# A change to a kernel

A Trainium2 kernel in raw Bass. Each change is traced through the code before it is run; then its result is given, and at the end why.

## The inputs

The reference program's inputs, by name, type and shape:

~~~text
L0_attn_x: float32 [2, 512, 256]
L0_attn_w_qkv: float32 [768, 256]
L0_attn_w_out: float32 [256, 256]
L0_ffn_Wg: float32 [16, 256]
L0_ffn_W1: float32 [16, 176, 256]
L0_ffn_W3: float32 [16, 176, 256]
L0_ffn_W2: float32 [16, 256, 176]
L0_ffn_Ws1: float32 [352, 256]
L0_ffn_Ws3: float32 [352, 256]
L0_ffn_Ws2: float32 [256, 352]
L0_c: float32 [2, 256]
L0_wmod: float32 [256, 1536]
L1_attn_Wq: float32 [256, 256]
L1_attn_bq: float32 [256]
L1_attn_Wk: float32 [16, 256]
L1_attn_bk: float32 [16]
L1_attn_Wv: float32 [16, 256]
L1_attn_bv: float32 [16]
L1_attn_Wo: float32 [256, 256]
L1_attn_bo: float32 [256]
L1_ffn_w12: float32 [8, 256, 256]
L1_ffn_w3: float32 [8, 256, 128]
L1_ffn_router_w: float32 [8, 256]
L1_ffn_expert_bias: float32 [8]
L1_ffn_sw1: float32 [1024, 256]
L1_ffn_sw2: float32 [1024, 256]
L1_ffn_sw3: float32 [256, 1024]
L1_c: float32 [2, 256]
L1_wmod: float32 [256, 1536]
~~~

## The kernel

This version passes the check below. Parts that the changes do not touch are left out, as marked.

~~~python
from contextlib import ExitStack
import numpy as np
import concourse.bass as bass
from concourse import mybir
F32 = mybir.dt.float32
F32R = mybir.dt.float32r
I32 = mybir.dt.int32
ACT = mybir.ActivationFunctionType
ALU = mybir.AluOpType
X = mybir.AxisListType.X
P = 128
B, S, D = 2, 512, 256
KC = D // P
NT = S // P
H, DH = 16, 16
UNITS = B * H
WIN = 64
KEYS0 = P + WIN
NEG = -2.0 ** 100
EPS = 1e-5
SCALE = DH ** -0.5
VW = 2 * DH
OC = H * VW // P
ROWS = 4 * DH
ROWSM = ROWS + 2
MAX_BANK = [4, 6]
Y_BANK = [0, 2]
LOGIT_BANK = 5
GATE_BANK = [6, 5]
SLOTS = 4
QUADS = UNITS // SLOTS
BQ = QUADS // B
# ... lines 33 to 37 left out
O_BANK = [6, 7]
SPAN0 = NT * KEYS0
EXPERTS = [16, 8]
INTER = [176, 128]
SHARED = [352, 1024]
SHT = [-(-n // P) for n in SHARED]
TILES = [SHT[l] + EXPERTS[l] * INTER[l] // P for l in range(2)]
GR = 16
EG = P // GR
HALVES = [n // EG for n in EXPERTS]
TW = 2 * D + D
SELK = 32
EARLY = 2
EU = 2 * EARLY
CONSTS = 35
RSQRT_MAGIC = float(0x5F3759DF)
def build(nc, io, out):
    ctx = ExitStack()
    with ctx:
        def sb(name, shape, dt=F32):
            return ctx.enter_context(nc.sbuf_tensor(name, shape, dt))
        def sem(name):
            return ctx.enter_context(nc.semaphore(name))
        PS = ctx.enter_context(nc.psum_tensor("PS", [P, 8, 512], F32))
        q_scr = [nc.dram_tensor(f"q{l}_scr", [UNITS, ROWSM, S], F32, kind="Internal").ap() for l in range(2)]
        k0_scr = nc.dram_tensor("k0_scr", [UNITS, 2, DH, S], F32, kind="Internal").ap()
        k1_scr = nc.dram_tensor("k1_scr", [B, 2, DH, S], F32, kind="Internal").ap()
        x = sb("x", [P, B, NT, D])
        ident = sb("ident", [P, P])
        identR = sb("identR", [P, P], F32R)
        maskR = sb("maskR", [P, 5 * KEYS0 + 3 * P], F32R)
        mask0 = [maskR[:, 0:2 * KEYS0], maskR[:, KEYS0:3 * KEYS0]]
        mask0T = maskR[:, 3 * KEYS0:5 * KEYS0]
        mask1 = maskR[:, 5 * KEYS0:5 * KEYS0 + 2 * P]
        mask1T = maskR[:, 5 * KEYS0 + 2 * P:]
        headmask = sb("headmask", [P, H])
        zeroR = sb("zeroR", [P, P], F32R)
        tri = sb("tri", [P, 16, 16])
        ct = sb("ct", [P, 2, KC, B])
# ... lines 77 to 116 left out
        V = sb("V", [P, NT, UNITS, DH])
# ... lines 118 to 162 left out
        mod_ps = sem("mod_ps")
        modT_taken = sem("modT_taken")
        gate_taken = sem("gate_taken")
# ... lines 166 to 176 left out
        qlo = sem("qlo")
        v_taken = sem("v_taken")
        v1_taken = sem("v1_taken")
        q0F_ready = sem("q0F_ready")
        qF_ready = sem("qF_ready")
        scr0_written = [sem(f"scr0_written{m}") for m in range(4)]
        scr1_written = sem("scr1_written")
# ... lines 184 to 207 left out
        SPANS = [[(2, TILES[0] // 2)], [(2, SHT[1] // 2), (SHT[1] // 2, TILES[1] // 2)]]
        def routed(l, p, s):
            return 2 * p + s >= SHT[l]
        block = ctx.enter_context(nc.Block())
        def store_maxima(eng, l, b):
            for part, done in ((0, "mhi"), (1, "mlo")):
                eng.wait_ge(at[l][done], b + 1)
                eng.dma_start(q_scr[l][b * H:(b + 1) * H, ROWS + part, :].rearrange("u (t q) -> u t q", q=P),
                              mxT[part][:, b, :].bitcast(F32)).then_inc(at[l][f"mw{b}"], 16)
        @block.sync
        def _(sp):
            def load(name, dst, src):
                sp.dma_start(dst, src).then_inc(loaded[name], 16)
# ... lines 221 to 241 left out
            for n, (name, w) in enumerate((("wout0", OC), ("wq1", KC), ("wout1", OC))):
                if n:
                    sp.wait_ge(split, n)
                else:
                    sp.wait_ge(wqkv_ready, 1)
                load(name, w_flat[:, 0:w, :], io[name].rearrange("k p n -> p k n"))
            for b in range(B):
                for i, m in enumerate(ORDER0[b]):
                    u = b * H + 8 * (m % 2)
                    for part, done in ((0, qhi), (1, qlo)):
                        sp.wait_ge(done, 4 * b + i + 1)
                        src = qkR[part][:, m, :].bitcast(F32)
                        if m >= 2:
                            sp.dma_start(k0_scr[u:u + 8, part, :, :], src).then_inc(scr0_written[m], 16)
                        else:
                            for row in (2 * part, 2 * part + 1):
                                sp.dma_start(q_scr[0][u:u + 8, row * DH:(row + 1) * DH, :], src)\
                                    .then_inc(scr0_written[m], 16)
            def load_keys_major(l, u):
                s = u % SLOTS
                if u >= SLOTS:
                    sp.wait_ge(at[l]["st"], u - 3)
                sp.dma_start(qk[s][0:ROWSM, 0:S].bitcast(F32), q_scr[l][u, :, :]).then_inc(at[l][f"qk{s}"], 16)
                if l == 0:
                    rows = k0_scr[u, :, :, :].rearrange("r d t -> (r d) t")
                    for half in range(2):
                        sp.dma_start(qk[s][half * ROWS // 2:(half + 1) * ROWS // 2, S + WIN:].bitcast(F32), rows)\
                            .then_inc(at[l][f"qk{s}"], 16)
            def load_attention(l):
                for b in range(B):
                    sp.wait_ge(at[l][f"mw{b}"], 16 * 2)
                    for u in range(b * H, (b + 1) * H):
                        load_keys_major(l, u)
# ... lines 275 to 279 left out
            def load_ffn(l, p, s, i):
                if not (isinstance(p, int) and p == 0):
                    sp.wait_ge(ff[l]["split"], 2 * p + s - 1)
                sp.dma_start(fw[s][:, :], io[f"ffn{l}"][bass.ds(i, 1), :, :].rearrange("a p n -> (a p) n"))\
                    .then_inc(ff[l][f"w{s}"], 16)
            def load_ffn_all(l):
                for s in range(2):
                    load_ffn(l, 0, s, s)
                with sp.Fori(1, TILES[l] // 2) as p:
                    for s in range(2):
                        load_ffn(l, p, s, 2 * p + s)
                if TILES[l] % 2:
                    load_ffn(l, TILES[l] // 2, 0, TILES[l] - 1)
# ... lines 293 to 319 left out
        def _(pool):
            order = [0]
            def then(ins):
                order[0] += 1
                ins.then_inc(pool_order, 1)
                pool.wait_ge(pool_order, order[0])
            for tile in [cparts[:, :, :, :], V1[:, :, :, :], zeroR[:, :].bitcast(F32), k1[:, :, :].bitcast(F32)] \
                    + [t[:, :].bitcast(F32) for t in qk] + [t[:, :, :] for t in Vs]:
                nc.gpsimd.memset(tile, 0.0).then_inc(consts, 1)
# ... lines 329 to 331 left out
            for to, (start, end) in ((0, (0, 2)), (2, (1, 3)), (4, (2, 5))):
                nc.gpsimd.tensor_copy(maskR[:, to * KEYS0:(to + end - start) * KEYS0],
                                      mask_raw[:, start * KEYS0:end * KEYS0]).then_inc(consts, 1)
            pool.wait_ge(loaded["csel"], 16)
# ... lines 336 to 349 left out
            def ge(s, value):
                if not (isinstance(value, int) and value <= 0):
                    pool.wait_ge(s, value)
            def take_values(g):
                if g >= 2:
                    pool.wait_ge(at[0]["o"], g - 1)
                for s in range(SLOTS):
                    nc.gpsimd.tensor_tensor(Vs[SLOTS * (g % 2) + s][:, :, 0:DH], V[:, :, SLOTS * g + s, :],
                                            zeroR[:, 0:NT * DH].bitcast(F32).rearrange("p (t d) -> p t d", d=DH), ALU.add)\
                        .then_inc(at[0]["vs"], 1)
            def out_low(l, g):
                pool.wait_ge(at[l]["oh"], g + 1)
                b, c = g // BQ, g % BQ
                nc.gpsimd.tensor_tensor(oT[b][1][:, c, :], oN, oT[b][0][:, c, :].bitcast(F32), ALU.subtract)\
                    .then_inc(at[l]["ol"], 1)
            def attention(l):
                if l == 0:
                    pool.wait_ge(v_taken, 2 * B)
                    take_values(0)
                for g in range(QUADS):
                    if l == 0 and g + 1 < QUADS:
                        take_values(g + 1)
                    out_low(l, g)
            def weights_low(l, i, s):
                f = ff[l]
                if isinstance(i, int) and i < 2:
                    pool.wait_ge(f[f"w{s}"], 16)
                    pool.wait_ge(f["hi_w"], i + 1)
                else:
                    pool.wait_ge(f["hi_w"], i + 1)
                nc.gpsimd.tensor_tensor(fwR[s][1], fw[s][:, :], fwR[s][0].bitcast(F32), ALU.subtract)\
                    .then_inc(f["split"], 1)
            def early_unit(l, u, b):
                f = ff[l]
                pool.wait_ge(f["hi"], u + 1)
                nc.gpsimd.tensor_tensor(hidR[b][1], hid[b], hidR[b][0].bitcast(F32), ALU.subtract)\
                    .then_inc(f["early_lo"], 1)
            for l in range(2):
# ... lines 388 to 397 left out
                if TILES[l] % 2:
                    weights_low(l, TILES[l] - 1, 0)
        @block.tensor
        def _(pe):
            def ge(s, value):
                if not (isinstance(value, int) and value <= 0):
                    pe.wait_ge(s, value)
            PASSES = ((0, 0), (0, 1), (1, 0))
            def product(dst, left, right, chunks, **flags):
                n, total = 0, chunks * len(PASSES)
                for c in range(chunks):
                    for a, b in PASSES:
                        ins = nc.tensor.matmul(dst, left(a, c), right(b, c), start=n == 0, stop=n == total - 1)
                        n += 1
                return ins
            def shifts(l, j, bank):
                col = (0, 1, 3, 4)[j // 2] * D + (j % 2) * P
                for k in range(KC):
                    ins = nc.tensor.matmul(PS[:, bank, (l * 8 + j) * B:(l * 8 + j + 1) * B], wmod[l][:, k, col:col + P],
                                           sc[:, l, k, :], start=k == 0, stop=k == KC - 1)
                return ins
# ... lines 419 to 423 left out
            def shifts_rest0():
                pe.wait_ge(loaded["wmod0b"], 16)
                pe.wait_ge(v_taken, 2 * B)
                for j in range(4, 8):
                    ins = shifts(0, j, LOGIT_BANK)
                ins.then_inc(mod_ps, 1)
            def shifts1():
                pe.wait_ge(loaded["wmod1"], 16)
                for j in range(8):
                    ins = shifts(1, j, 7)
                ins.then_inc(mod_ps, 1)
            def gates(l):
                pe.wait_ge(scb_done, l + 1)
                if l == 0:
                    pe.wait_ge(loaded["wmod0b"], 16)
                    pe.wait_ge(v_taken, 2 * B)
                for g in range(2):
                    for b in range(B):
                        col = (2, 5)[g] * D
                        for k in range(KC):
                            ins = nc.tensor.matmul(PS[:, GATE_BANK[l] + g, b * D:(b + 1) * D],
                                                   scb[:, k * B + b, :],
                                                   wmod[l][:, k, col:col + D], start=k == 0, stop=k == KC - 1)
                ins.then_inc(mod_ps, 1)
            def norm_transposes(n):
                for b in range(B):
                    pe.wait_ge(xn_ready[b], n + 1)
                    if n == 0:
                        pe.wait_ge(loaded["ident"], 16)
                    if n == 2 and b == 0:
                        pe.wait_ge(gate_taken, 4)
                    if b == 1 and n < 3:
                        pe.wait_ge((modT_taken, modT_taken, shifts1_taken)[n], (1, 2, 1)[n])
                    for c in range(KC):
                        for t in range(NT):
                            ins = nc.tensor.transpose(PS[:, 4 + 2 * b + c, t * P:(t + 1) * P],
                                                      xnb[b][:, t, c * P:(c + 1) * P], ident[:, :])
                    ins.then_inc(xt_ready, 1)
            norm_transposes(0)
            BANK0 = ((0, 1, 2, 3, 4, 5), (5, 6, 7, 5, 6, 7))
            def project0(b, m):
                if m == 0:
                    pe.wait_ge(hl_ready, 2 * b + 2)
                    pe.wait_ge(wqkv_ready, 1)
                if b and m == 0:
                    pe.wait_ge(v_taken, 2)
                if b and m >= 3:
                    pe.wait_ge(q0F_ready, m - 2)
                bank = BANK0[b][m]
                if m < 4:
                    product(PS[:, bank, :], lambda a, c: wqkv[a][:, c, m * P:(m + 1) * P],
                            lambda a, c: hR[a][:, c, b, :], KC).then_inc(proj, 1)
                    return
                for j in range(2):
                    t = 2 * (m - 4) + j
                    ins = product(PS[:, bank, j * D:(j + 1) * D], lambda a, c: hR[a][:, c, b, t * P:(t + 1) * P],
                                  lambda a, c: wqkv[a][:, c, 2 * D:3 * D], KC)
                ins.then_inc(proj, 1)
            BANKS1 = ((0, 1, 2, 3), (7, 6, 7, 6))
            def project1(b, m):
                if m == 0:
                    pe.wait_ge(hl_ready, 2 * (4 + b) + 2)
                    if b == 0:
                        pe.wait_ge(x_new, 2 * B * 2)
                        pe.wait_ge(loaded["wkv1"], 16)
                        pe.wait_ge(split, 2)
                if b and m >= 2:
                    pe.wait_ge(qF_ready, 3 + m - 1)
                bank = BANKS1[b][m]
                if m < 2:
                    ins = product(PS[:, bank, :], lambda a, c: wq1[a][:, c, m * P:(m + 1) * P],
                                  lambda a, c: hR[a][:, c, b, :], KC)
                elif m == 2:
                    for c in range(KC):
                        ins = nc.tensor.matmul(PS[:, bank, :], wkv1[:, c, 0:P], hF[:, c, b, :],
                                               start=c == 0, stop=c == KC - 1)
                else:
                    for t in range(NT):
                        for c in range(KC):
                            ins = nc.tensor.matmul(PS[:, bank, t * DH:(t + 1) * DH], hF[:, c, b, t * P:(t + 1) * P],
                                                   wkv1[:, c, P:], start=c == 0, stop=c == KC - 1)
                ins.then_inc(proj, 1)
            def scores(l, g, s, b):
                a = at[l]
                u = 4 * g + s
                ge(a["qm"], u + 1)
                if l == 0:
                    k = qkR[0][:, bass.ds(2 + (g - BQ * b) // 2, 1), :].rearrange("p m t -> p (m t)")
                    for t in range(NT):
                        bank, col = 2 * (s % 2) + t // 2, (t % 2) * KEYS0
                        if t % 2 == 0:
                            ge(a["mxd"], 2 * (u - 2) + t // 2 + 1)
                            nc.tensor.matmul(PS[:, bank, 0:2 * KEYS0], identR[:, :], mask0[t // 2], start=True, stop=True)
                        before = WIN * (t > 0)
                        ins = nc.tensor.matmul(PS[:, bank, col + WIN - before:col + KEYS0], qm[s][:, t * P:(t + 1) * P],
                                               k[:, t * P - before:(t + 1) * P], start=False, stop=True,
                                               skip_group_check=True)
                        if t % 2:
                            ins.then_inc(a["s"], 1)
                    return
                ge(a["mxd"], 3 * (u - 1))
                for qt in range(NT):
                    bank, col = BANK1[qt]
                    bank += 3 * (s % 2)
                    diagonal = WIDTH1[qt] - qt * P
                    nc.tensor.matmul(PS[:, bank, col:col + WIDTH1[qt]], qm[s][:, qt * P:(qt + 1) * P],
                                     qkR[0][:, 2, 0:WIDTH1[qt]], start=True, stop=True)
                    ins = nc.tensor.matmul(PS[:, bank, col + qt * P:col + WIDTH1[qt]], identR[:, :],
                                           mask1[:, 0:diagonal], start=False, stop=True, skip_group_check=True)
                    if qt:
                        ins.then_inc(a["s"], 1)
            def max_rows(l, b):
                a = at[l]
                pe.wait_ge(a["mxd"], (2, 3)[l] * H * (b + 1))
                if b:
                    pe.wait_ge(a["mlo"], 1)
                nc.tensor.transpose(PS[0:H * NT, MAX_BANK[l], 0:P], nmx[:, b * H * NT:(b + 1) * H * NT], ident[:, :])\
                    .then_inc(a["mt"], 1)
            def maxima_pass(l, beside):
                pe.wait_ge(consts, CONSTS)
                if l == 0:
                    pe.wait_ge(qlo, 4)
                else:
                    pe.wait_ge(v1_taken, 1)
                for b in range(B):
                    pe.wait_ge(qhi, (4, 6)[b] if l == 0 else 4 * B + 3 * (b + 1))
                    for s in range(SLOTS):
                        scores(l, BQ * b, s, b)
                        for work in beside[b][s]:
                            work()
                    if b:
                        if l:
                            pe.wait_ge(v1_taken, 2)
                        max_rows(l, 0)
                        if l == 0:
                            pe.wait_ge(qhi, 4 * B)
                    with pe.Fori(BQ * b + 1, BQ * (b + 1)) as g:
                        for s in range(SLOTS):
                            scores(l, g, s, b)
                max_rows(l, 1)
            def keys_major(l, u):
                a = at[l]
                s, b = u % SLOTS, u // H
                pe.wait_ge(a[f"qk{s}"], (48, 16)[l] * (u // SLOTS + 1))
                if u >= 2:
                    pe.wait_ge(a["p"], u - 1)
                if l == 0:
                    for kb in range(NT):
                        bank, col = 2 * (s % 2) + kb // 2, (kb % 2) * KEYS0
                        if kb % 2 == 0:
                            nc.tensor.matmul(PS[:, bank, 0:2 * KEYS0], identR[:, :], mask0T, start=True, stop=True)
                        ins = nc.tensor.matmul(PS[:, bank, col:col + KEYS0], qk[s][:, S + WIN + kb * P:S + WIN + (kb + 1) * P],
                                               qk[s][:, kb * P:kb * P + KEYS0], start=False, stop=True,
                                               skip_group_check=True)
                    ins.then_inc(a["st"], 1)
                    return
                for kb in ORDER1:
                    n = (NT - kb) * P
                    bank, col = 3 * (s % 2) + START1[kb] // S, START1[kb] % S
                    nc.tensor.matmul(PS[:, bank, col:col + n], k1[:, b, kb * P:(kb + 1) * P], qk[s][:, kb * P:S],
                                     start=True, stop=True)
                    ins = nc.tensor.matmul(PS[:, bank, col:col + P], identR[:, :], mask1T, start=False, stop=True,
                                           skip_group_check=True)
                ins.then_inc(a["st"], 1)
            def values(l, g):
                a = at[l]
                if g >= 2:
                    pe.wait_ge(a["oe"], g - 1)
                if l == 0:
                    pe.wait_ge(a["vs"], SLOTS * (g + 1))
                pe.wait_ge(a["p"], SLOTS * (g + 1))
                for kb in range(NT):
                    for s in range(SLOTS):
                        slot = SLOTS * (g % 2) + s
                        if l == 0:
                            col, n = kb * KEYS0, min(KEYS0, S - kb * P)
                            v = Vs[slot][:, kb, :]
                        else:
                            col, n = START1[kb], S - kb * P
                            v = V1[:, kb, g // BQ, :]
                        ins = nc.tensor.matmul(PS[s * VW:(s + 1) * VW, O_BANK[g % 2], kb * P:kb * P + n], v,
                                               probs[l][slot][:, col:col + n],
                                               start=kb == 0, stop=kb == NT - 1, skip_group_check=True,
                                               tile_position=(0, s * VW))
                ins.then_inc(a["o"], 1)
            def project_out(l, b, chunks, first, tiles=range(NT)):
                for t in tiles:
                    dst = PS[:, Y_BANK[b] + t // 2, (t % 2) * D:(t % 2 + 1) * D]
                    for c in chunks:
                        for i, (a, w) in enumerate(PASSES):
                            start = first and c == chunks[0] and i == 0
                            ins = nc.tensor.matmul(dst, oT[b][a][:, c, t * P:(t + 1) * P], wout[l][w][:, c, :],
                                                   start=start, stop=c == OC - 1 and i == len(PASSES) - 1,
                                                   skip_group_check=not first)
                    if t % 2 and chunks[-1] == OC - 1:
                        ins.then_inc(y_ps, 1)
            def values_pass(l):
                for s in range(2):
                    keys_major(l, s)
                if l == 0:
                    shifts_rest0()
                    gates(0)
                pe.wait_ge(at[l]["mlo"], B)
                if l == 0:
                    pe.wait_ge(gate_taken, 2)
                for s in range(2, SLOTS):
                    keys_major(l, s)
                for g in range(1, QUADS):
                    keys_major(l, SLOTS * g)
                    keys_major(l, SLOTS * g + 1)
                    values(l, g - 1)
                    keys_major(l, SLOTS * g + 2)
                    keys_major(l, SLOTS * g + 3)
                values(l, QUADS - 1)
                pe.wait_ge(split, (1, 3)[l])
                pe.wait_ge(at[l]["ol"], BQ)
                project_out(l, 0, range(OC), True, (0,))
            def next0(*ms):
                return [lambda m=m: project0(1, m) for m in ms]
            for m in range(6):
                project0(0, m)
            maxima_pass(0, ([next0(m) for m in range(4)], [next0(4), [], next0(5), []]))
            values_pass(0)
            def out_projection(l):
                zero(*range(Y_BANK[1], Y_BANK[1] + 2))
                project_out(l, 0, range(OC), True, range(1, NT))
                pe.wait_ge(at[l]["ol"], QUADS - 1)
                project_out(l, 1, range(OC - 1), False)
                pe.wait_ge(at[l]["ol"], QUADS)
                project_out(l, 1, range(OC - 1, OC), False)
            def logits(l):
                E = EXPERTS[l]
                pe.wait_ge(loaded[f"wg{l}"], 16)
                for b in range(B):
                    pe.wait_ge(h_ready[b], 2 * (2 * l + 1) + 2)
                    for t in range(NT):
                        for c in range(KC):
                            ins = nc.tensor.matmul(PS[:, LOGIT_BANK, (b * NT + t) * E:(b * NT + t + 1) * E],
                                                   hF[:, c, b, t * P:(t + 1) * P], wg[l][:, c, :],
                                                   start=c == 0, stop=c == KC - 1)
                ins.then_inc(lg_ps, 1)
            def combine_rows(l):
                pe.wait_ge(cp_ready, l + 1)
                for b in range(B):
                    for t in range(NT):
                        ins = nc.tensor.transpose(PS[0:SELK, 6 + b, t * P:(t + 1) * P], cparts[:, b, t, :], ident[:, :])
                    ins.then_inc(cT_ps, 1)
            def combine_table(l, h):
                for b in range(B):
                    if h == 0:
                        pe.wait_ge(cT_ready, 2 * l + 2)
                    else:
                        pe.wait_ge(cB_ready, b + 1)
                    nc.tensor.matmul(PS[:, 6 + b, :], cselR[:, h, :], cT[:, b, :], start=True, stop=True)\
                        .then_inc(cB_ps, 1)
            def zero(*banks):
                for bank in banks:
                    nc.tensor.matmul(PS[:, bank, :], zeroR[:, :], maskR[:, 0:S], start=True, stop=True)
            def ffn(l):
                f = ff[l]
                pe.wait_ge(hl_ready, 2 * (2 * (2 * l + 1) + 1) + 2)
                def down(p, s, b):
                    u = 4 * p + 2 * s + b
                    if isinstance(u, int) and u < EU:
                        ge(f["early_lo"], u + 1)
                    else:
                        ge(f["lo"], u + 1 - EU)
                    for t in range(NT):
                        for i, (a, w) in enumerate(PASSES):
                            ins = nc.tensor.matmul(PS[:, 2 * b + t // 2, (t % 2) * D:(t % 2 + 1) * D],
                                                   hidR[b][a][:, t * P:(t + 1) * P], fwR[s][w][:, 2 * D:],
                                                   start=False, stop=True, skip_group_check=True)
                    ins.then_inc(f["w2"], 1)
                def up(p, s, b):
                    u = 4 * p + 2 * s + b
                    if b == 0:
                        ge(f["split"], 2 * p + s + 1)
                    for i, name in enumerate("gu"):
                        if i == 0:
                            ge(f["silu"], u)
                        elif isinstance(u, int) and u == 0:
                            pe.wait_ge((z_ready, ez_ready)[l], l + 1)
                        elif isinstance(u, int) and u <= EU:
                            ge(f["early_hid"], u)
                        else:
                            ge(f["gu"], u - EU)
                        product(PS[:, 4 + i, :], lambda a, c: fwR[s][a][:, i * D + c * P:i * D + (c + 1) * P],
                                lambda a, c: hR[a][:, c, b, :], KC).then_inc(f[name], 1)
                def pair(p):
                    for s in range(2):
                        up(p, s, 0)
                        if s == 1:
                            down(p, 0, 1)
                        else:
                            down(p - 1, 1, 1)
                        up(p, s, 1)
                        down(p, s, 0)
                up(0, 0, 0)
                up(0, 0, 1)
                down(0, 0, 0)
                up(0, 1, 0)
                down(0, 0, 1)
                up(0, 1, 1)
                down(0, 1, 0)
                up(1, 0, 0)
                down(0, 1, 1)
                combine_rows(l)
                up(1, 0, 1)
                combine_table(l, 0)
                down(1, 0, 0)
                if HALVES[l] > 1:
                    combine_table(l, 1)
                up(1, 1, 0)
                down(1, 0, 1)
                up(1, 1, 1)
                down(1, 1, 0)
                with pe.Fori(2, TILES[l] // 2) as p:
                    pair(p)
                p = TILES[l] // 2
                if TILES[l] % 2:
                    up(p, 0, 0)
                    down(p - 1, 1, 1)
                    up(p, 0, 1)
                    down(p, 0, 0)
                    down(p, 0, 1)
                else:
                    down(p - 1, 1, 1)
            out_projection(0)
            norm_transposes(1)
            zero(0, 1, 2, 3)
            logits(0)
            ffn(0)
            shifts1()
            gates(1)
            norm_transposes(2)
            for m in range(4):
                project1(0, m)
            maxima_pass(1, ([[lambda m=m: project1(1, m)] for m in range(4)], [[]] * SLOTS))
            pe.wait_ge(k1_loaded, 16 * 2 * B)
            values_pass(1)
            out_projection(1)
            norm_transposes(3)
            zero(0, 1, 2, 3)
            logits(1)
            ffn(1)
        @block.scalar
        def _(act):
            def ge(s, value):
                if not (isinstance(value, int) and value <= 0):
                    act.wait_ge(s, value)
            act.wait_ge(loaded["ct"], 16)
            nc.scalar.activation(sc[:, :, :, :], ct[:, :, :, :], ACT.Silu).then_inc(sc_done, 1)
            def gates(l):
                act.wait_ge(mod_ps, (3, 5)[l])
                bank = GATE_BANK[l]
                for g in range(2):
                    nc.scalar.activation(gate[:, l, g, :, :].rearrange("p b d -> p (b d)"), PS[:, bank + g, :],
                                         ACT.Copy, scale=2.0).then_inc(gate_taken, 1)
            def norm(n):
                l, j = n // 2, 4 * (n % 2)
                act.wait_ge(rs_ready, n + 1)
                for t in range(NT):
                    ins = nc.scalar.activation(xnb[1][:, t, :], x[:, 1, t, :], ACT.Identity, bias=nm[:, 1, t:t + 1],
                                               scale=rs[:, 1, t:t + 1])
                ins.then_inc(xn_ready[1], 1)
                for b in range(B):
                    if b:
                        act.wait_ge(xt_ready, 2 * n + 2)
                        act.wait_ge(modT_taken, (1, 2, 4, 4)[n])
                        for c in range(KC):
                            nc.scalar.activation(hF[:, c, 1, :], PS[:, 6 + c, :], ACT.Identity,
                                                 bias=modT[:, l, j + c, 1:2], scale=modT[:, l, j + 2 + c, 1:2])\
                                .then_inc(h_ready[1], 1)
                    for c in range(KC):
                        act.wait_ge(h_ready[b], 2 * n + c + 1)
                        nc.scalar.activation(hR[0][:, c, b, :], hF[:, c, b, :], ACT.Copy).then_inc(hi_ready, 1)
            act.wait_ge(loaded["wqkv"], 16)
            nc.scalar.activation(wqkv[0][:, :, :], w_raw[:, :, :], ACT.Copy).then_inc(wqkv_high, 1)
            norm(0)
            def mask_q(l, b, g, s):
                a = at[l]
                u = 4 * g + s
                ge(a["s"], (2, 3)[l] * (u - 3))
                head = g - BQ * b
                nc.scalar.activation(qm[s][:, :], qkR[0][:, bass.ds(head // 2, 1), :].rearrange("p m t -> p (m t)").bitcast(F32),
                                     ACT.Copy, scale=headmask[:, bass.ds(4 * head + s, 1)]).then_inc(a["qm"], 1)
            def mask_first(l, b):
                act.wait_ge(qhi, (0, 4 * B)[l] + (4, 3)[l] * b + 2)
                act.wait_ge(loaded["headmask"], 16)
                for s in range(SLOTS):
                    mask_q(l, b, BQ * b, s)
            def mask_rest(l, b):
                with act.Fori(BQ * b + 1, BQ * (b + 1)) as g:
                    for s in range(SLOTS):
                        mask_q(l, b, g, s)
            def max_high(l, b):
                a = at[l]
                act.wait_ge(a["mt"], b + 1)
                nc.scalar.activation(mxT[0][:, b, :], PS[0:H * NT, MAX_BANK[l], 0:P], ACT.Copy).then_inc(a["mhi"], 1)
                if b:
                    store_maxima(act, l, b)
            def take_v(b):
                for i in range(2):
                    act.wait_ge(proj, 6 * b + 4 + i + 1)
                    for j in range(2):
                        ins = nc.scalar.activation(
                            V[:, 2 * i + j, b * H:(b + 1) * H, 0:DH],
                            PS[:, 4 + 2 * b + i, j * D:(j + 1) * D].rearrange("p (h d) -> p h d", d=DH), ACT.Copy)
                    ins.then_inc(v_taken, 1)
            for m in range(4):
                act.wait_ge(proj, m + 1)
                nc.scalar.activation(qkR[0][:, m, :], PS[:, m, :], ACT.Copy, scale=SCALE if m < 2 else 1.0).then_inc(qhi, 1)
            mask_first(0, 0)
            take_v(0)
            for m in range(4):
                act.wait_ge(proj, 6 + m + 1)
                nc.scalar.activation(q0F[:, m, :], PS[:, (5, 6, 7, 5)[m], :], ACT.Copy, scale=SCALE if m < 2 else 1.0)\
                    .then_inc(q0F_ready, 1)
            mask_rest(0, 0)
            act.wait_ge(at[0]["s"], 2 * H)
            def q0_high(ms):
                for m in ms:
                    act.wait_ge(scr0_written[m], 16 * (4, 2)[m // 2])
                    act.wait_ge(q0F_ready, m + 1)
                    nc.scalar.activation(qkR[0][:, m, :], q0F[:, m, :], ACT.Copy).then_inc(qhi, 1)
            q0_high(ORDER0[1][:2])
            mask_first(0, 1)
            q0_high(ORDER0[1][2:])
            take_v(1)
            max_high(0, 0)
            mask_rest(0, 1)
            max_high(0, 1)
            def exponentials(l, u):
                a = at[l]
                g, h, slot = u // SLOTS, u % 2, u % (2 * SLOTS)
                if g >= 2 and u % SLOTS == 0:
                    act.wait_ge(a["o"], g - 1)
                act.wait_ge(a["st"], u + 1)
                if l == 0:
                    nc.scalar.activation(
                        probs[l][slot][:, 0:SPAN0].rearrange("p (a k) -> p a k", k=2 * KEYS0),
                        PS[:, 2 * h:2 * h + 2, 0:2 * KEYS0], ACT.Exp)\
                        .then_inc(a["p"], 1)
                    return
                flat = PS[:, 3 * h:3 * h + 3, :].rearrange("p a q -> p (a q)")
                nc.scalar.activation(probs[l][slot][:, 0:SPAN1], flat[:, 0:SPAN1], ACT.Exp).then_inc(a["p"], 1)
            def attention(l):
                if l == 0:
                    act.wait_ge(split, 3)
                for u in range(UNITS):
                    exponentials(l, u)
                    if l == 0 and u == 1:
                        gates(0)
            attention(0)
            def take_rows(l):
                for b in range(B):
                    act.wait_ge(cT_ps, 2 * l + b + 1)
                    nc.scalar.activation(cT[:, b, :], PS[0:SELK, 6 + b, :], ACT.Copy).then_inc(cT_ready, 1)
            def take_table(l):
                for i in range(HALVES[l] * B):
                    act.wait_ge(cB_ps, l * HALVES[0] * B + i + 1)
                    nc.scalar.activation(cB[i % B][i // B], PS[:, 6 + i % B, :], ACT.Copy).then_inc(cB_ready, 1)
            def weights_high(l, p, s):
                f = ff[l]
                i = 2 * p + s
                ge(f[f"w{s}"], 16 * (p + 1))
                if isinstance(i, int) and i < 2:
                    if l:
                        act.wait_ge(ff[0]["w2"], 2 * TILES[0])
                else:
                    ge(f["w2"], 2 * (i - 1))
                nc.scalar.activation(fwR[s][0], fw[s][:, :], ACT.Copy).then_inc(f["hi_w"], 1)
            def ffn(l):
                f = ff[l]
                def silu(u, b):
                    ge(f["g"], u + 1)
                    nc.scalar.activation(gact[b], PS[:, 4, :], ACT.Silu).then_inc(f["silu"], 1)
                def high(u, b):
                    ge(f["w2"], u - 1)
                    nc.scalar.activation(hidR[b][0], hid[b], ACT.Copy).then_inc(f["hi"], 1)
                def early_unit(u, b):
                    ge(f["early_hid"], u - 1)
                    silu(u, b)
                    ge(f["early_hid"], u + 1)
                    high(u, b)
                def unit(u, b, routed):
                    if isinstance(u, int) and u < EU + B:
                        ge(f["early_hid"], u - 1)
                    else:
                        ge(f["gu"], u - 1 - EU)
                    silu(u, b)
                    if routed:
                        ge(f["hid"], u + 1 - 2 * SHT[l])
                    else:
                        ge(f["gu"], u + 1 - EU)
                    high(u, b)
                def pair(p, one, following, kind=None, beside=(None, None)):
                    for s in range(2):
                        for b in range(B):
                            u = 4 * p + 2 * s + b
                            if one is unit:
                                unit(u, b, routed(l, p if kind is None else kind, s))
                            else:
                                one(u, b)
                            if s == 0 and beside[b]:
                                beside[b](l)
                            if b == 0 and (one is unit or s == 1) and (s == 0 or following):
                                weights_high(l, p + s, 1 - s)
                pair(0, early_unit, True)
                pairs = TILES[l] // 2
                pair(1, unit, True, beside=(take_rows, take_table))
                for start, end in SPANS[l]:
                    with act.Fori(start, end - (end == pairs)) as p:
                        pair(p, unit, True, start)
                pair(pairs - 1, unit, TILES[l] % 2)
                if TILES[l] % 2:
                    for b in range(B):
                        unit(4 * pairs + b, b, True)
            for i in range(2):
                weights_high(0, 0, i)
# ... lines 944 to 948 left out
            nc.scalar.activation(modT[:, 1, :, :].rearrange("p j b -> p (j b)"), PS[:, 7, 8 * B:2 * 8 * B], ACT.Copy)\
                .then_inc(shifts1_taken, 1)
            gates(1)
            norm(2)
            act.wait_ge(loaded["bq"], 16)
# ... lines 954 to 956 left out
            def take_q1(b, m):
                act.wait_ge(proj, 6 * B + 4 * b + m + 1)
                bank = ((0, 1, 2), (7, 6, 7))[b][m]
                bias, scale = (bqs[:, m:m + 1], SCALE) if m < KC else (bk[:, :], 1.0)
                nc.scalar.activation(qF[:, m, :], PS[:, bank, :], ACT.Identity, bias=bias, scale=scale).then_inc(qF_ready, 1)
            def q1_high(b, m):
                act.wait_ge(qF_ready, 3 * b + m + 1)
                nc.scalar.activation(qkR[0][:, m, :], qF[:, m, :], ACT.Copy).then_inc(qhi, 1)
            for m in range(3):
# ... lines 966 to 990 left out
        def _(dve):
            order = [0]
            def then(ins):
                order[0] += 1
                ins.then_inc(dve_order, 1)
                dve.wait_ge(dve_order, order[0])
            def ge(s, value):
                if not (isinstance(value, int) and value <= 0):
                    dve.wait_ge(s, value)
            tt, ts, stt = nc.vector.tensor_tensor, nc.vector.tensor_scalar, nc.vector.scalar_tensor_tensor
            dve.wait_ge(sc_done, 1)
            def spread_silu(l):
                nc.vector.tensor_copy(scb[:, :, :], sc[:, l, :, :].rearrange("p k b -> p (k b)").unsqueeze(2)
                                      .to_broadcast([P, KC * B, P])).then_inc(scb_done, 1)
            def statistics(b, tiles):
                for t in tiles:
                    ins = nc.vector.bn_stats(stats[:, b, t, :], x[:, b, t, :])
                ins.then_inc(stats_done, 1)
                def aggregate(count):
                    dve.wait_ge(stats_done, count)
                    for t in tiles:
                        ins = nc.vector.bn_aggr(mv[:, b, t, :], stats[:, b, t, :])
                    ins.then_inc(mv_done, 1)
                return aggregate
# ... lines 1015 to 1045 left out
            def first_modulation():
                dve.wait_ge(mod_ps, 1)
                then(nc.vector.tensor_copy(flatT[:, 0:4 * B], PS[:, 7, 0:4 * B]))
                scales = modT[:, 0, 2:4, :]
                ts(scales, scales, 1.0, None, ALU.add).then_inc(modT_taken, 1)
                dve.wait_ge(modT_taken, 1)
            def modulation_rest0():
                dve.wait_ge(mod_ps, 2)
                then(nc.vector.tensor_copy(flatT[:, 4 * B:8 * B], PS[:, LOGIT_BANK, 4 * B:8 * B]))
                scales = modT[:, 0, 6:8, :]
                ts(scales, scales, 1.0, None, ALU.add).then_inc(modT_taken, 1)
                dve.wait_ge(modT_taken, 2)
            def modulation1():
                dve.wait_ge(shifts1_taken, 1)
                for j in (2, 6):
                    scales = modT[:, 1, j:j + 2, :]
                    ts(scales, scales, 1.0, None, ALU.add).then_inc(modT_taken, 1)
                dve.wait_ge(modT_taken, 4)
            def gate_steps(l):
                g = gate[:, l, :, :, :].rearrange("p g b d -> p (g b d)")
                dve.wait_ge(gate_taken, 2 * (l + 1))
                then(ts(gsign, g, 0.0, 0.5, ALU.is_ge, ALU.subtract))
                then(stt(g, g, -1.0, g, ALU.mult, ALU.max))
                then(stt(g, g, 0.5, gsign, ALU.max, ALU.mult))
# ... lines 1070 to 1073 left out
            def maxima(l, g, s):
# ... lines 1075 to 1077 left out
                if l == 0:
                    for i in range(2):
                        ge(a["s"], 2 * u + i + 1)
                        nc.vector.tensor_reduce(nmx[:, bass.ds(NT * u + 2 * i, 2)],
                                                PS[:, 2 * h + i, 0:2 * KEYS0].rearrange("p (t k) -> p t k", k=KEYS0),
                                                X, ALU.max, negate=True).then_inc(a["mxd"], 1)
                    return
                for bank, qt, k, w in ((0, 0, 2, 2 * P), (1, 2, 1, 3 * P), (2, 3, 1, 4 * P)):
                    ge(a["s"], 3 * u + bank + 1)
                    nc.vector.tensor_reduce(nmx[:, bass.ds(NT * u + qt, k)],
                                            PS[:, 3 * h + bank, 0:k * w].rearrange("p (t k) -> p t k", k=w),
                                            X, ALU.max, negate=True).then_inc(a["mxd"], 1)
            def max_low(l, b):
                a = at[l]
                dve.wait_ge(a["mhi"], b + 1)
                tt(mxT[1][:, b, :], PS[0:H * NT, MAX_BANK[l], 0:P], mxT[0][:, b, :].bitcast(F32), ALU.subtract)\
                    .then_inc(a["mlo"], 1)
# ... lines 1095 to 1112 left out
            def maxima_first(l, b):
                for s in range(SLOTS):
                    maxima(l, BQ * b, s)
            def maxima_rest(l, b):
                with dve.Fori(BQ * b + 1, BQ * (b + 1)) as g:
                    for s in range(SLOTS):
                        maxima(l, g, s)
            def outputs_pass(l):
                for g in range(QUADS):
                    outputs(l, g)
            for m in range(4):
                dve.wait_ge(qhi, m + 1)
                stt(qkR[1][:, m, :], PS[:, m, :], SCALE if m < 2 else 1.0, qkR[0][:, m, :].bitcast(F32),
                    ALU.mult, ALU.subtract).then_inc(qlo, 1)
            maxima_first(0, 0)
# ... lines 1128 to 1138 left out
            outputs_pass(0)
            def gated(l, which, banks, done, count):
                n = 2 * l + which
                aggregate = None
                for k in range(2 * B):
                    b, i = k // 2, k % 2
                    dve.wait_ge(done, count(b, i))
                    y = PS[:, banks[b] + i, :].rearrange("p (t d) -> p t d", d=D)
                    tmp = ytmp[:, 2 * i:2 * i + 2, :]
# ... lines 1148 to 1157 left out
            def add_output_bias():
                dve.wait_ge(loaded["bo"], 16)
                gated_bias = ytmp[:, 0:B, :]
                then(tt(gated_bias, gate[:, 1, 0, :, :], bo[:, :].unsqueeze(1).to_broadcast([P, B, D]), ALU.mult))
                for b in range(B):
                    ins = tt(x[:, b, :, :], x[:, b, :, :], gated_bias[:, b, :].unsqueeze(1).to_broadcast([P, NT, D]), ALU.add)
                then(ins)
            def add_attention(l):
                gated(l, 0, Y_BANK, y_ps, lambda b, i: 4 * l + 2 * b + i + 1)
            def early_product(l, u):
                f = ff[l]
                ge(f["early_lo"], u - 1)
                dve.wait_ge(f["silu"], u + 1)
                dve.wait_ge(f["u"], u + 1)
                tt(hid[u % 2], gact[u % 2], PS[:, 5, :], ALU.mult).then_inc(f["early_hid"], 1)
# ... lines 1173 to 1187 left out
            def combine_parts(c, E):
                rows = cparts[:, :, :, :].rearrange("p b t k -> p (b t) k")
                then(nc.vector.tensor_copy(cR[:, :, 0:E], c))
                hi = cR[:, :, 0:E].bitcast(F32)
                nc.vector.tensor_copy(rows[:, :, 0:E], hi)
                tt(rows[:, :, 16:16 + E], c, hi, ALU.subtract).then_inc(cp_ready, 1)
            def router0():
                E, G, T = EXPERTS[0], 4, B * NT
# ... lines 1196 to 1212 left out
                early_product(0, 0)
                chosen = ranks(masked[:, :, :], 4, E, tri, lambda i: early_product(0, i + 1) if i < EU - 1 else None)
                then(tt(masked[:, :, :], prob[:, :, :], chosen, ALU.mult))
                combine_parts(masked[:, :, :], E)
            def router1():
                E, T = EXPERTS[1], B * NT
# ... lines 1219 to 1232 left out
            def ffn(l):
                f = ff[l]
                def unit(u, b, half):
                    if isinstance(u, int) and u < EU + B:
                        dve.wait_ge(f["early_lo"], u - 1)
                    ge(f["silu"], u + 1)
                    ge(f["u"], u + 1)
                    tt(hid[b] if half is None else gu[b], gact[b], PS[:, 5, :], ALU.mult).then_inc(f["gu"], 1)
                    if half is not None:
                        ge(f["gu"], u + 1 - EU)
                        tt(hid[b], gu[b], cB[b][half], ALU.mult).then_inc(f["hid"], 1)
                    ge(f["hi"], u + 1)
                    tt(hidR[b][1], hid[b], hidR[b][0].bitcast(F32), ALU.subtract).then_inc(f["lo"], 1)
                def pair(p, kind):
                    for s in range(2):
                        half = (s + SHT[l]) % HALVES[l] if routed(l, kind, s) else None
                        for b in range(B):
                            if half is not None and isinstance(p, int) and b == 0:
                                dve.wait_ge(cB_ready, sum(HALVES[:l + 1]) * B)
                            unit(4 * p + 2 * s + b, b, half)
                pair(1, 1)
                dve.wait_ge(cB_ready, sum(HALVES[:l + 1]) * B)
                for start, end in SPANS[l]:
                    with dve.Fori(start, end) as p:
                        pair(p, start)
                if TILES[l] % 2:
                    for b in range(B):
                        unit(4 * (TILES[l] // 2) + b, b, (TILES[l] - 1 - SHT[l]) % HALVES[l])
                dve.wait_ge(f["lo"], 2 * TILES[l] - EU)
                gated(l, 1, (0, 2), f["w2"], lambda b, i: 2 * TILES[l] - 1 + b)
# ... lines 1263 to 1271 left out
            def q1_low(b):
                for m in range(3):
                    dve.wait_ge(qhi, 4 * B + 3 * b + m + 1)
                    tt(qkR[1][:, m, :], qF[:, m, :], qkR[0][:, m, :].bitcast(F32), ALU.subtract).then_inc(qlo, 1)
            def take_v1(b):
                dve.wait_ge(proj, 6 * B + 4 * b + 4)
                tt(V1[:, :, b, 0:DH], PS[:, (3, 6)[b], 0:NT * DH].rearrange("p (t d) -> p t d", d=DH),
                   bv[:, :].unsqueeze(1).to_broadcast([P, NT, DH]), ALU.add).then_inc(v1_taken, 1)
# ... lines 1280 to 1311 left out
def chunked_T(w):
    return np.ascontiguousarray(w.T.reshape(KC, P, w.shape[0]))
def by_output_rows(w):
    w = np.pad(w.T.reshape(H, DH, D), ((0, 0), (0, VW - DH), (0, 0)))
    return np.ascontiguousarray(w.reshape(OC, P, D))
def ffn_tiles(l, routed, shared):
    tiles = []
    for r, sh in zip(routed, shared):
        sh = np.pad(sh, ((0, SHT[l] * P - sh.shape[0]), (0, 0)))
        r = r.reshape(HALVES[l], EG, INTER[l] // GR, GR, D).transpose(2, 0, 1, 3, 4).reshape(-1, D)
        tiles.append(np.concatenate([sh, r], 0).reshape(TILES[l], P, D))
    up = [w.transpose(0, 2, 1).reshape(TILES[l], KC, P, P).transpose(0, 2, 1, 3).reshape(TILES[l], P, D) for w in tiles[:2]]
    return np.ascontiguousarray(np.concatenate(up + [tiles[2]], 2))
def kernel(**inputs):
# ... lines 1326 to 1329 left out
    arrays = {
# ... lines 1331 to 1336 left out
        "wkv1": chunked_T(np.concatenate([np.tile(i["L1_attn_Wk"], (P // DH, 1)), i["L1_attn_Wv"]], 0)),
        "wout1": by_output_rows(i["L1_attn_Wo"]),
        "wg0": chunked_T(i["L0_ffn_Wg"]), "wg1": chunked_T(i["L1_ffn_router_w"]),
        "bq": np.ascontiguousarray(i["L1_attn_bq"].reshape(KC, P).T), "bk": np.tile(i["L1_attn_bk"], P // DH).reshape(P, 1),
# ... lines 1341 to 1349 left out
    io = {k: nc.dram_tensor(f"in_{k}", v.shape, F32, kind="ExternalInput").ap() for k, v in arrays.items()}
    out = nc.dram_tensor("out", (B * S, D), F32, kind="ExternalOutput").ap()
# ... lines 1352 to 1355 left out
~~~

## The check

Each version is built for the chip and then run in the instruction-level simulator with its race detector on. The run must end, and the outputs must be finite and agree with the reference within bounds. A version can fail by a data race, a semaphore race, a deadlock, NaN or inf, wrong values, a read of memory that it has not written, or a refusal by the build. The simulator fills memory that was never written with NaN and refuses most reads of bytes that still belong to an earlier tile.

## Change 1, to the kernel above

~~~diff
--- before.py
+++ after.py
@@ -503,6 +503,9 @@
                             ins = nc.tensor.matmul(PS[:, bank, t * DH:(t + 1) * DH], hF[:, c, b, t * P:(t + 1) * P],
                                                    wkv1[:, c, P:], start=c == 0, stop=c == KC - 1)
                 ins.then_inc(proj, 1)
+            def filler(count, bank):
+                for _ in range(count):
+                    nc.tensor.matmul(PS[:, bank, :], zeroR[:, :], maskR[:, 0:S], start=True, stop=True)
             def scores(l, g, s, b):
                 a = at[l]
                 u = 4 * g + s
@@ -546,6 +549,12 @@
                 else:
                     pe.wait_ge(v1_taken, 1)
                 for b in range(B):
+                    if b and l == 0:
+                        pe.wait_ge(v_taken, 2)
+                        filler(8, 4)
+                    elif b:
+                        pe.wait_ge(qF_ready, 6)
+                        filler(9, 7)
                     pe.wait_ge(qhi, (4, 6)[b] if l == 0 else 4 * B + 3 * (b + 1))
                     for s in range(SLOTS):
                         scores(l, BQ * b, s, b)
@@ -560,6 +569,8 @@
                     with pe.Fori(BQ * b + 1, BQ * (b + 1)) as g:
                         for s in range(SLOTS):
                             scores(l, g, s, b)
+                if l:
+                    filler(7, 7)
                 max_rows(l, 1)
             def keys_major(l, u):
                 a = at[l]
@@ -618,11 +629,13 @@
                     if t % 2 and chunks[-1] == OC - 1:
                         ins.then_inc(y_ps, 1)
             def values_pass(l):
-                for s in range(2):
-                    keys_major(l, s)
                 if l == 0:
                     shifts_rest0()
                     gates(0)
+                else:
+                    filler(10, 7)
+                for s in range(2):
+                    keys_major(l, s)
                 pe.wait_ge(at[l]["mlo"], B)
                 if l == 0:
                     pe.wait_ge(gate_taken, 2)
@@ -651,6 +664,7 @@
                 project_out(l, 1, range(OC - 1), False)
                 pe.wait_ge(at[l]["ol"], QUADS)
                 project_out(l, 1, range(OC - 1, OC), False)
+                filler(30, 7)
             def logits(l):
                 E = EXPERTS[l]
                 pe.wait_ge(loaded[f"wg{l}"], 16)
@@ -755,6 +769,7 @@
             ffn(0)
             shifts1()
             gates(1)
+            filler(7, 5)
             norm_transposes(2)
             for m in range(4):
                 project1(0, m)
@@ -869,11 +884,10 @@
                 nc.scalar.activation(probs[l][slot][:, 0:SPAN1], flat[:, 0:SPAN1], ACT.Exp).then_inc(a["p"], 1)
             def attention(l):
                 if l == 0:
+                    gates(0)
                     act.wait_ge(split, 3)
                 for u in range(UNITS):
                     exponentials(l, u)
-                    if l == 0 and u == 1:
-                        gates(0)
             attention(0)
             def take_rows(l):
                 for b in range(B):
~~~

### Trace

**Step 1. The hunks, in order.**
- (a) New PE helper `filler(count, bank)`: `count` matmuls of `zeroR` by `maskR[:, 0:S]` into all 512 columns of one bank, `start=True`, with no semaphore.
- (b) `maxima_pass`, `b == 1`: for `l == 0`, wait `v_taken` 2 then 8 fillers to bank 4; for `l == 1`, wait `qF_ready` 6 then 9 fillers to bank 7.
- (c) `maxima_pass` end, `l == 1`: 7 fillers to bank 7 before `max_rows(1, 1)`.
- (d) `values_pass`: `shifts_rest0()` (bank 5) and `gates(0)` (banks 6, 7) move ahead of `keys_major` 0 and 1; for `l == 1`, 10 fillers to bank 7 come first.
- (e) `out_projection` end: 30 fillers to bank 7, both layers.
- (f) Main PE sequence: 7 fillers to bank 5 between `gates(1)` and `norm_transposes(2)`.
- (g) ACT `attention(0)`: `gates(0)` moves from after `exponentials(0, 1)` to before `split` 3.

**Step 2. Legality and operands of the helper.** The shape is that of the existing `zero`: stationary [128, 128] F32R, moving [128, 512] F32R, one full bank. Does the first filler read unwritten bytes? `zeroR` is memset and `maskR` copied on Pool with `.then_inc(consts, 1)`, and `maxima_pass` begins with `pe.wait_ge(consts, CONSTS)`. Every filler follows that wait, so the operands are in place.

**Step 3. Bank 4, layer 0.** The last readers of bank 4 before the fillers are ACT's `take_v(0)`, i = 0, from bank `4 + 2 * 0 + 0`. Its two increments bring `v_taken` to 2, which the new wait names. Around it, `BANK0[1]` is (5, 6, 7, 5, 6, 7) and layer-0 scores use banks 0 to 3. `max_rows(0, 0)` writes bank 4 later on the same PE queue, and the PSUM page of the Trainium skill says matmuls start and complete in program order. Bank 4 is clear.

**Step 4. Bank 7, layer 1, maxima.** `BANKS1[1]` is (7, 6, 7, 6). `take_q1(1, 0)` and `take_q1(1, 2)` read bank 7; m = 2 raises `qF_ready` to 6. DVE's `take_v1(1)` reads bank 6. So 6 covers the last read of bank 7. Can the wait hang? The next wait is `qhi` 4 * 2 + 6 = 14, which counts all six `q1_high` calls, and the last of these waits `qF_ready` 6 itself; nothing new is required. Score banks are `bank + 3 * (s % 2)` over 0 to 5 (`maxima` reads `3 * h + bank`), and `MAX_BANK[1]` is 6. Fillers (c) and the ten in (d) use the same idle bank; `values(1, 1)` writes it later in PE order.

**Step 5. The reorder in layer 0.** `shifts_rest0` waits `wmod0b` and `v_taken` 4, then writes bank 5. Is the ACT read of bank 5 for `q0F` m = 3 finished? `maxima_pass` waited `qhi` 8, and the `q0_high` calls behind that count wait `q0F_ready` up to 4. `gates(0)` writes banks 6 and 7, whose last readers are `take_v(1)`, covered by `v_taken` 4.

`mod_ps` becomes 2, then 3. ACT's moved `gates(0)` waits 3, after `max_high(0, 1)`, which needs `mt` 2 from `max_rows(0, 1)`, issued before `values_pass`. PE needs no exponential to reach `mod_ps` 3, so there is no cycle. `gate_taken` 2 still stands before `keys_major` 2, hence before `values(0, 0)` writes bank 6. `keys_major` 0 and 1 write banks 0 to 3, whose score readers were counted by `mxd` 64 in `max_rows`. The lines declaring `gate` and those placing `gate_steps` on DVE are left out and are not guessed at.

**Step 6. The thirty fillers.** The last quad is g = 7, with `O_BANK[1]` = 7. PE has passed `ol` 8; `out_low` for g = 7 waits `oh` 8 and reads `oN`. The body of `outputs` is left out, but `oN` and `oT` are the results formed from that bank, so its data reads come before `ol` 8. Afterwards `norm_transposes` rewrites bank 7 from the PE queue. Meanwhile `gated` reads banks 0 to 3, which the fillers do not touch. No fault appears in the printed lines.

**Step 7. Bank 5 after `gates(1)`.** `GATE_BANK = [6, 5]`, so `gates(1)` writes `PS[:, GATE_BANK[l] + g, b * D:(b + 1) * D]`: g = 0 fills all 512 columns of bank 5, g = 1 fills bank 6. The last matmul increments `mod_ps`. Counting: first shifts 1, rest 2, gates(0) 3, shifts1 4, gates(1) 5.

ACT's `gates(1)` does `act.wait_ge(mod_ps, (3, 5)[l])` and then reads `PS[:, bank + g, :]` with bank 5 first, incrementing `gate_taken` to 3 and 4. Between `gates(1)` and `filler(7, 5)` does any PE wait hold back the fillers? `filler` has no wait, and `gates` ends with the increment. The guard `pe.wait_ge(gate_taken, 4)` sits inside `norm_transposes(2)`, after the fillers.

So the first filler follows the last gate matmul directly, while ACT starts its bank 5 read only once that matmul has completed. Seven 512-column writes overlap or precede the read, on all four quadrants. Each has `start=True` and a zero stationary operand, so the layer-1 attention gate would be overwritten with zeros. The PSUM page of the Trainium skill adds that a TensorE write and a ScalarE read of one bank and quadrant at once raise a collision error rather than being arbitrated.

**Step 8. Could something else order it?** The only path from the ACT read back to PE is `gate_taken`, or ACT's later work such as `norm(2)` seen through `xn_ready`; both waits are in `norm_transposes(2)`. Nor does the read precede the fillers by construction: it depends on `mod_ps` 5, raised immediately before them. The pair is unordered on every schedule.

**Step 9. Weighing.** The fillers on banks 4 and 7 and the reorder close on `v_taken`, `qF_ready` 6, `ol` 8 and `gate_taken` 2. `filler(7, 5)` does not close: it writes the bank that holds `gate[:, 1, 0]` before ACT is known to have read it. Wrong values (zeroed gates) would follow, but the unordered PE write against the ACT read is what the race detector should report first. The forecast is a data race on PSUM bank 5.

Verdict before the run: it fails with a data race (chance of passing: 3 in 100).

### Result

The version failed with a data race.

~~~text
PsumBankConflict: PSUM bank conflict (core 0): Activation READ(PS) and the earlier PE WRITE(PS) both use PSUM bank 5, partitions 0-31, and nothing orders them: the earlier instruction is PE instruction #2065 and engine Activation is only synchronized with PE instructions through #2058.
Prior Instruction I-2128 :  PE Matmult out=[dt.float32@PS_set+2560:[[4096, 128], [1, 512]]] in=[dt.float32r@maskR_set:[[1344, 128], [1, 512]], dt.float32r@zeroR_set:[[128, 128], [1, 128]]] start_tensor_calc=True stop_tensor_calc=True tile_size=(128, 128) tile_position=(0, 0) 
Current Instruction I-3956 : ACT Activation wait:S[mod_ps]>=5 out=[dt.float32@gate_set+1024:[[2048, 128], [1, 512]]] in=[dt.float32@PS_set+2560:[[4096, 128], [1, 512]], 0, 2, 0] func=ActivationFunctionType.Copy  update:S[gate_taken]++1
~~~

## Trying a fix

Step 7 found this fault. The prior matmul, PE #2065, is a `filler(7, 5)` write to bank 5. The reader is `gates(1)` on ACT at `mod_ps` 5, ordered only with PE through #2058. The fillers need an idle bank. Bank 4 was last read by layer 0's `silu`, which the final `down` covers through `lo`.

~~~diff
--- before.py
+++ after.py
@@ -770,5 +770,5 @@
             shifts1()
             gates(1)
-            filler(7, 5)
+            filler(7, 4)
             norm_transposes(2)
             for m in range(4):
~~~

The last `down` of `ffn(0)` waits `lo` 46, which DVE raises after waiting `silu` 50, so every ACT read of bank 4 is over. `shifts1` and `gates(1)` use banks 7, 5 and 6, and `norm_transposes(2)` rewrites bank 4 later in PE order. No wait or count changes. The risk left is a hidden fault among the layer-1 fillers on bank 7, or a reader in left-out lines; the printed counts cover the former. Chance of passing: 90 in 100.

The patched version passed the check.

The run confirms the cure: the fillers now write bank 4, with no wait added and no part of the change given up. The patched version was not run on a chip. The forecast's "the printed counts cover the former" goes too far: that `outputs` has finished reading bank 7 before `filler(30, 7)` rests on its left-out body. No run tested the bank 7 fillers or the layer-0 reorder alone. The printed code shows no other place to mend.

## Why change 1 failed

The PSUM page of the Trainium skill decides it: a TensorE write and a ScalarE read of one bank and quadrant need a semaphore between them. Before the change, `pe.wait_ge(gate_taken, 4)` in `norm_transposes(2)` stood ahead of PE's next write to bank 5. On a chip, by that page, an overlap raises an error and mostly returns wrong data; fillers that land first leave zeros for ACT to read.

The trace in hindsight. The forecast was right. Step 7 decided it, and step 8 closed the other paths back to PE. The phrase "zeroed gates" in step 9 holds only for what ACT reads: the printed lines of `gate_steps` turn a zero into max(0, 0.5) * 0.5 = 0.25, not zero. Step 7's "overlap or precede the read" is too firm: nothing orders the seven fillers and the read, so some of them may also come after it. Step 6 rested partly on left-out lines: it took `outputs` to have finished with bank 7 before `ol` 8. Step 4 rested partly on the left-out `BANK1` and on the unprinted part of `maxima`. The patched version keeps those fillers and the layer-0 reorder, so the simulator accepts them together; it settles nothing about a chip.

To carry over. When a PE write to PSUM, such as a filler matmul, is inserted, check that semaphores order every earlier read of that bank and quadrant by another engine before it, directly or through other engines: the existing guard may stand in the next function, after the insertion.
